# A change to a kernel

A Trainium2 kernel in Tile for eight cores. Each change is traced through the code before it is run; then its result is given, and at the end why.

## The inputs

From the reference program:

~~~python
kernel_name = 'mk_sandwich_d1_jaxref_r4_60825c'
~~~

The reference program's inputs, by name, type and shape, before any split over the cores:

~~~text
L0_attn_hidden_states: bfloat16 [4, 1024, 512]
L0_attn_Wq: bfloat16 [2048, 512]
L0_attn_bq: bfloat16 [2048]
L0_attn_Wk: bfloat16 [512, 512]
L0_attn_bk: bfloat16 [512]
L0_attn_Wv: bfloat16 [512, 512]
L0_attn_bv: bfloat16 [512]
L0_attn_Wo: bfloat16 [512, 2048]
L0_ffn_gate_w: bfloat16 [32, 512]
L0_ffn_bias_corr: bfloat16 [32]
L0_ffn_up_w: bfloat16 [32, 256, 512]
L0_ffn_down_w: bfloat16 [32, 512, 256]
L0_ffn_shared_up_w: bfloat16 [1024, 512]
L0_ffn_shared_down_w: bfloat16 [512, 1024]
~~~

## The kernel

This version passes the check below.

~~~python
import contextlib
import numpy as np
import concourse.bass as bass
import concourse.tile as tile
from concourse import mybir
from concourse.libnrt import PhysicalAddress, get_dma_mask_from_physical, logical_to_physical_core_id
F = mybir.dt.float32
B = mybir.dt.bfloat16
U32 = mybir.dt.uint32
A = mybir.AluOpType
AF = mybir.ActivationFunctionType
X = mybir.AxisListType.X
PSUM = bass.MemoryType.PSUM
POOL = mybir.EngineType.Pool
GROUPS = [list(range(8))]
PAD = -(2.0 ** 99)
HIT = -(2.0 ** 100)
def input_shard_spec():
    c8 = ("core_a", "core_b", "hbm")
    return {
        "L0_attn_hidden_states": (("core_a", "core_b"), "hbm", None),
        "L0_attn_Wq": (c8, None),
        "L0_attn_Wk": (c8, None),
        "L0_attn_Wv": (c8, None),
        "L0_attn_Wo": (None, c8),
        "L0_ffn_up_w": (c8, None, None),
        "L0_ffn_down_w": (c8, None, None),
        "L0_ffn_shared_up_w": (c8, None),
        "L0_ffn_shared_down_w": (None, c8),
    }
def _phys(arm, rank):
    return logical_to_physical_core_id(arm.logical - arm.logical % 8 + rank)
def _mask(arm, src, dst):
    return get_dma_mask_from_physical(_phys(arm, src), _phys(arm, dst))
def _send(cc, arm, dst_rank, out_ap, in_ap, sem):
    pa = PhysicalAddress.from_phys(_phys(arm, dst_rank))
    cc.remote_dma(out_ap, in_ap, remote_sem=sem, pid=pa.pnc, routing_id=pa.rid,
                  dma_engine_mask=_mask(arm, arm.logical % 8, dst_rank))
def _constants():
    p = np.arange(128)
    e, rt = p // 32, p % 32
    c = {}
    c["ident"] = np.eye(128)
    c["tri"] = (p[:, None] <= p[None, :])
    same = e[:, None] == e[None, :]
    c["pre"] = same & (rt[:, None] < rt[None, :])
    c["inc"] = same & (rt[:, None] <= rt[None, :])
    c["iota"] = np.tile(np.arange(256)[None, :], (128, 1))
    c["row"] = 128 * rt[:, None]
    cb = np.concatenate([np.asarray(v, np.float32) for v in c.values()], 1)
    cols, off = {}, 0
    for k, v in c.items():
        cols[k] = (off, v.shape[1])
        off += v.shape[1]
    f = {}
    f["slot"] = p[:, None] + 128 * np.arange(2)[None, :]
    f["trash"] = 3968.0 + p[:, None] + 128 * (np.arange(8)[None, :] % 2)
    cf = np.concatenate([np.asarray(v, np.float32) for v in f.values()], 1)
    off = 0
    for k, v in f.items():
        cols[k] = (off, v.shape[1])
        off += v.shape[1]
    return cb, cf, cols
def kernel(tc, ins, outs):
    import ml_dtypes
    nc = tc.nc
    V = nc.vector
    i = {k[3:]: v[tuple(slice(None) for _ in v.shape)] for k, v in ins.items()}
    out = outs[0][:, :, :]
    xin = i["attn_hidden_states"]
    cb_, cf_, ccol = _constants()
    ctb = nc.inline_tensor(cb_.astype(ml_dtypes.bfloat16), name="ctb")
    ctf = nc.inline_tensor(cf_, name="ctf")
    xg = nc.dram_tensor("xg", [4096, 512], B)
    dense = nc.dram_tensor("dense", [4096 + 256, 512], B)
    with contextlib.ExitStack() as st:
        sb = st.enter_context(tc.tile_pool(name="sb", bufs=1))
        wk = st.enter_context(tc.tile_pool(name="wk", bufs=2))
        ps = st.enter_context(tc.tile_pool(name="ps", bufs=1, space=PSUM))
        def trp():
            return ps.tile([128, 8, 128], B, name="tr", tag="mm", bufs=4)
        def mmp(shape):
            return ps.tile(shape, F, name="mm", tag="mm", bufs=4)
        def pair(which):
            return ps.tile([128, 2, 512], F, name="pr" + which, tag="pr" + which)
        def after(dma, ins):
            tc.add_manual_dep(dma.ins, ins.ins.name,
                              mybir.DependencyInfo(mybir.DependencyClass.Sync, mybir.DependencyReason.DATA),
                              reason="the send takes the DMA engines first")
        def transpose8(blocks, dst, eng):
            tp = trp()
            for n, b_ in enumerate(blocks):
                nc.tensor.transpose(tp[:, n, :], b_, ident)
            n = len(blocks)
            if eng == "a":
                nc.scalar.copy(dst, tp[:, 0:n, :])
            else:
                V.tensor_copy(dst, tp[:, 0:n, :])
        nc.scalar.preload_act_table_set("natural_log_exp_and_others")
        x = sb.tile([128, 4, 512], B, name="x")
        cst = sb.tile([128, cb_.shape[1]], B, name="cst")
        csf = sb.tile([128, cf_.shape[1]], F, name="csf")
        early = sb.tile([128, 16384], B, name="early", tag="FIN")
        def part_of(o, cnt, pat=None, **kw):
            ap = early[:, o:o + cnt]
            return ap.rearrange(pat, **kw) if pat else ap
        xnT = part_of(0, 2048, "p (a f) -> p a f", a=4)
        wkvn = part_of(2048, 1024, "p (n f) -> p n f", n=2)
        wkvs = part_of(3072, 512)
        wkv = part_of(6144, 4096, "p (r f) -> p r f", r=8)
        wqs = part_of(10240, 1024)
        won = part_of(11264, 1024, "p (a f) -> p a f", a=4)
        sun = part_of(12288, 512)
        sdn = part_of(12800, 512, "p (a f) -> p a f", a=4)
        wqn = part_of(13312, 1024, "p (a f) -> p a f", a=2)
        xT = part_of(14336, 2048, "p (t a f) -> p t a f", t=4, a=4)
        eun = sb.tile([128, 4, 2, 512], B, name="eun", tag="HS")
        edn = sb.tile([128, 4, 4, 256], B, name="edn", tag="YE")
        ld = nc.sync.dma_start
        la = nc.scalar.dma_start
        ld(out=cst[:, 0:128], in_=ctb[:, 0:128])
        for n, name in enumerate(("attn_Wk", "attn_Wv")):
            la(out=wkvn[0:64, n, :], in_=i[name])
        for t in range(4):
            ld(out=x[:, t, :], in_=xin[0, t * 128:(t + 1) * 128, :])
        ld(out=wqn, in_=i["attn_Wq"].rearrange("(h p) c -> p h c", p=128))
        gwn = sb.tile([32, 512], B, name="gwn")
        la(out=gwn[:], in_=i["ffn_gate_w"])
        brow = sb.tile([2, 1024], B, name="brow")
        V.memset(brow[:, 0:512], 1.0)
        bqn = sb.tile([16, 128], B, name="bqn")
        gbr = sb.tile([1, 32], B, name="gbr")
        nc.gpsimd.dma_start(out=brow[0:1, 0:512], in_=i["attn_bk"].unsqueeze(0))
        nc.gpsimd.dma_start(out=brow[0:1, 512:1024], in_=i["attn_bv"].unsqueeze(0))
        ld(out=won, in_=i["attn_Wo"].rearrange("(o p) e -> p o e", p=128))
        ld(out=sun, in_=i["ffn_shared_up_w"])
        ld(out=sdn, in_=i["ffn_shared_down_w"].rearrange("(o p) e -> p o e", p=128))
        nc.gpsimd.dma_start(out=bqn[:], in_=i["attn_bq"].rearrange("(h d) -> h d", d=128))
        nc.gpsimd.dma_start(out=gbr[:], in_=i["ffn_bias_corr"].unsqueeze(0))
        ld(out=cst[:, 128:], in_=ctb[:, 128:])
        ld(out=csf[:], in_=ctf[:])
        zero = sb.tile([128, 544], B, name="zero")
        nc.gpsimd.memset(zero[:], 0.0)
        def C(name):
            o, n = ccol[name]
            return (csf if name in ("slot", "trash") else cst)[:, o:o + n]
        ident = C("ident")
        iota = C("iota")
        ones = sb.tile([128, 128], B, name="ones")
        V.memset(ones[:], 1.0)
        def const(v, name):
            t_ = sb.tile([128, 1], F, name=name)
            V.memset(t_[:], v)
            return t_
        eps5, eps6, neg1, one = const(1e-5, "eps5"), const(1e-6, "eps6"), const(-1.0, "neg1"), const(1.0, "one")
        def ln_stats(src, name, mv=None):
            s6 = wk.tile([128, 6], F, name=name + "6", tag="s6")
            V.bn_stats(s6[:], src)
            if mv is None:
                mv = wk.tile([128, 2], F, name=name + "mv", tag="mv")[:]
            V.bn_aggr(mv, s6[:])
            rs = wk.tile([128, 1], F, name=name + "rs", tag="rs", bufs=4)
            nc.scalar.activation(rs[:], mv[:, 1:2], AF.Ln, bias=eps5[:])
            nc.scalar.activation(rs[:], rs[:], AF.Exp, scale=-0.5)
            return mv, rs
        st.enter_context(tc.manual_schedule(engines={mybir.EngineType.PE, mybir.EngineType.Activation, mybir.EngineType.DVE, POOL}))
        xn = sb.tile([128, 4, 512], B, name="xn", tag="N")
        mvx = sb.tile([128, 4, 2], F, name="mvx")
        big = sb.tile([128, 16384], B, name="big", tag="BIG")
        sqT = big[:, 0:8192].rearrange("p (h f) -> p h f", h=16)
        wqT = big[:, 8192:16384].rearrange("p (h c f) -> p h c f", h=16, c=4)
        wqd = big[:, 8192:16384].rearrange("p (r f) -> p r f", r=8)
        def xn_turn(t, eng):
            transpose8([xn[:, t, cc * 128:cc * 128 + 128] for cc in range(4)], xnT[:, :, t * 128:t * 128 + 128], eng)
        tp = trp()
        for n in range(2):
            for cc in range(4):
                nc.tensor.transpose(tp[:, n * 4 + cc, 0:64], wkvn[0:64, n, cc * 128:cc * 128 + 128], ident[0:64, 0:64])
        nc.scalar.copy(wkvs.rearrange("p (a f) -> p a f", a=8), tp[:, :, 0:64])
        with tc.collective(replica_groups=GROUPS, shared_outs=[wkv], sems=1, stream="wkv") as cc_:
            (s0,) = cc_.sems
            inc = cc_.remote_dma_broadcast_einops(wkv, wkvs, remote_sem=s0, repeat="R p f -> S p R f")
            cc_.wait_inc(s0, inc, acquire=[wkv])
        def ln1(t):
            _, rs = ln_stats(x[:, t, :], f"l1{t}", mvx[:, t, :])
            return lambda: V.tensor_scalar(xn[:, t, :], x[:, t, :], mvx[:, t, 0:1], rs[:], A.subtract, A.mult)
        turn = [ln1(0), ln1(1)]
        turn[0]()
        turn[1]()
        transpose8([wqn[:, h, cc * 128:cc * 128 + 128] for h in range(2) for cc in range(4)],
                   wqs.rearrange("p (h f) -> p h f", f=128), "a")
        with tc.collective(replica_groups=GROUPS, shared_outs=[wqd], sems=1, stream="wq") as cc_:
            (s0,) = cc_.sems
            inc = cc_.remote_dma_broadcast_einops(wqd, wqs, remote_sem=s0, repeat="R p f -> S p R f")
            wq_sent = cc_.last_trigger
            cc_.wait_inc(s0, inc, acquire=[wqd])
        after(ld(out=eun[:], in_=i["ffn_up_w"].rearrange("e (h p) d -> p e h d", p=128)), wq_sent)
        after(ld(out=edn[:], in_=i["ffn_down_w"].rearrange("e (o p) h -> p e o h", p=128)), wq_sent)
        turn = [ln1(2), ln1(3)]
        turn[0]()
        turn[1]()
        xn_turn(0, "a")
        xn_turn(1, "a")
        gwp = trp()
        for cc in range(4):
            nc.tensor.transpose(gwp[:, cc, 0:32], gwn[:, cc * 128:cc * 128 + 128], ident[0:32, 0:32])
        gwT = sb.tile([128, 4, 32], B, name="gwT")
        V.tensor_copy(gwT[:], gwp[:, 0:4, 0:32])
        bvp = mmp([128, 512])
        nc.tensor.matmul(bvp[:], lhsT=ones[0:1, :], rhs=brow[0:1, 512:1024], start=True, stop=True)
        bvb = sb.tile([128, 4, 128], F, name="bvb")
        nc.scalar.copy(bvb[:].rearrange("p g e -> p (g e)"), bvp[:])
        bqp = trp()
        nc.tensor.transpose(bqp[:, 0, 0:16], bqn[:], ident[0:16, 0:16])
        bq = sb.tile([128, 16], F, name="bq")
        bq1 = sb.tile([128, 16], F, name="bq1")
        V.tensor_copy(bq[:], bqp[:, 0, 0:16])
        V.tensor_scalar(bq1[:], bq[:], 1.0, None, A.add)
        xn_turn(2, "a")
        xn_turn(3, "v")
        wonp = sb.tile([128, 2, 4, 128], B, name="wonp")
        for a in range(2):
            for hh in range(2):
                for c in range(2):
                    nc.gpsimd.tensor_copy(wonp[:, a, :, 64 * c + 32 * hh:64 * c + 32 * hh + 32],
                                          won[:, :, 128 * hh + 64 * a + 32 * c:128 * hh + 64 * a + 32 * c + 32])
        def wkvT(n, cc):
            return wkv[:, :, n * 256 + cc * 64:n * 256 + cc * 64 + 64]
        sk = sb.tile([128, 4, 512], B, name="sk", tag="S")
        vx = sb.tile([128, 4, 4, 129], B, name="vx", tag="T")
        nc.gpsimd.memset(vx[:, :, :, 128:129], 1.0)
        for t in range(4):
            kp = mmp([128, 512])
            for cc in range(4):
                nc.tensor.matmul(kp[:], lhsT=xnT[:, cc, t * 128:t * 128 + 128], rhs=wkvT(0, cc), start=cc == 0, stop=False)
            nc.tensor.matmul(kp[:], lhsT=ones[0:2, :], rhs=brow[:, 0:512], start=False, stop=True)
            ek = wk.tile([128, 512], B, name="ek", tag="em")
            nc.scalar.activation(ek[:], kp[:], AF.Exp, bias=neg1[:])
            V.scalar_tensor_tensor(out=sk[:, t, :], in0=ek[:], scalar=1.0, in1=kp[:], op0=A.min, op1=A.max)
            vp = mmp([128, 512])
            for cc in range(4):
                nc.tensor.matmul(vp[:], lhsT=xnT[:, cc, t * 128:t * 128 + 128], rhs=wkvT(1, cc), start=cc == 0, stop=cc == 3)
            V.tensor_tensor(vx[:, t, :, 0:128], vp[:].rearrange("p (g e) -> p g e", g=4), bvb[:], A.add)
        def woT(h):
            return wst[:, h // 2, (h % 2) * 512:(h % 2) * 512 + 512]
        def wg(h):
            return wst[:, h // 2, 1024 + (h % 2) * 64:1024 + (h % 2) * 64 + 64]
        def suT(hb, cc):
            return sst[:, hb, cc * 128:cc * 128 + 128]
        def sdT(hb):
            return sst[:, hb, 512:1024]
        kv = sb.tile([128, 4, 129], B, name="kv")
        ksb = sb.tile([128, 4, 32], B, name="ksb")
        def qhead(h):
            qp = mmp([128, 512])
            for cc in range(4):
                nc.tensor.matmul(qp[:], lhsT=wqT[:, h, cc, :], rhs=xnT[:, cc, :], start=cc == 0, stop=cc == 3)
            eq = wk.tile([128, 512], B, name="eq", tag="eq", bufs=3)
            nc.scalar.activation(eq[:], qp[:], AF.Exp, bias=bq[:, h:h + 1])
            em = wk.tile([128, 512], B, name="em", tag="em")
            V.tensor_scalar(em[:], eq[:], 1.0, None, A.min)
            V.scalar_tensor_tensor(out=sqT[:, h, :], in0=qp[:], scalar=bq1[:, h:h + 1], in1=em[:], op0=A.add, op1=A.max)
        rr = {}
        def norm(j):
            np_ = pair("n")[:, 0, :]
            for q4 in range(4):
                nc.tensor.matmul(np_[32 * q4:32 * q4 + 32, :], lhsT=ksb[:, j // 2, :], rhs=sqT[:, 2 * j + q4 % 2, :],
                                 start=True, stop=True, tile_position=(0, 32 * q4))
            r = rr[j] = wk.tile([128, 512], F, name="r", tag="r")
            nc.scalar.activation(r[:], np_, AF.Ln, bias=eps6[:])
            nc.scalar.activation(r[:], r[:], AF.Exp, scale=-1.0)
        def attend(j):
            ap_ = pair("a")
            for a in range(2):
                for q4 in range(4):
                    c0 = 64 * a + 32 * (q4 // 2)
                    nc.tensor.matmul(ap_[32 * q4:32 * q4 + 32, a, :], lhsT=kv[:, j // 2, c0:c0 + 32], rhs=sqT[:, 2 * j + q4 % 2, :],
                                     start=True, stop=True, tile_position=(0, 32 * q4))
            V.tensor_tensor(sqT[:, 2 * j:2 * j + 2, :], ap_[:], rr[j][:].unsqueeze(1).broadcast_to([128, 2, 512]), A.mult)
        zps = {}
        def proj(t, heads=range(16)):
            if t not in zps:
                zps[t] = (mmp([128, 512])[:], mmp([128, 64])[:]) if t == 0 else (lambda q: (q[:, 0, :], q[:, 1, 0:64]))(pair("na"[t % 2]))
            z, lz = zps[t]
            for h in heads:
                at = sqT[:, h, t * 128:t * 128 + 128]
                nc.tensor.matmul(z, lhsT=at, rhs=woT(h), start=h == 0, stop=h == 15)
                nc.tensor.matmul(lz, lhsT=at, rhs=wg(h), start=h == 0, stop=h == 15)
        gbg = sb.tile([128, 2, 32], F, name="gbg")
        gb, ngs = gbg[:, 0, :], gbg[:, 1, :]
        lx = sb.tile([128, 4, 32], F, name="lx")
        def gate_terms():
            gbp = mmp([128, 2, 32])
            nc.tensor.matmul(gbp[:, 0, :], lhsT=ones[0:1, :], rhs=gbr[:], start=True, stop=True)
            for cc in range(4):
                nc.tensor.matmul(gbp[:, 1, :], lhsT=ones[:], rhs=gwT[:, cc, :], start=cc == 0, stop=cc == 3)
            V.tensor_copy(gb, gbp[:, 0, :])
            V.tensor_scalar(ngs, gbp[:, 1, :], -1.0, None, A.mult)
            lxp = mmp([128, 4, 32])
            for t in range(4):
                for cc in range(4):
                    nc.tensor.matmul(lxp[:, t, :], lhsT=xT[:, t, cc, :], rhs=gwT[:, cc, :], start=cc == 0, stop=cc == 3)
            V.tensor_copy(lx[:], lxp[:])
        qhead(0)
        qhead(1)
        kvs = sb.tile([128, 516], B, name="kvs")
        for g2 in range(2):
            kvp = mmp([128, 2, 129])
            for gg in range(2):
                g = g2 * 2 + gg
                for t in range(4):
                    nc.tensor.matmul(kvp[:, gg, :], lhsT=sk[:, t, g * 128:g * 128 + 128], rhs=vx[:, t, g, :], start=t == 0, stop=t == 3)
            if g2:
                V.tensor_copy(kvs[:, g2 * 258:g2 * 258 + 258], kvp[:].rearrange("p g e -> p (g e)"))
            else:
                nc.scalar.copy(kvs[:, g2 * 258:g2 * 258 + 258], kvp[:].rearrange("p g e -> p (g e)"))
        kvr = sb.tile([128, 516], B, name="kvr")
        with tc.collective(replica_groups=GROUPS, shared_outs=[kvr[:]], sems=1, stream="kv") as cc_:
            (s0,) = cc_.sems
            for arm in tc.SwitchCoreId([POOL], n=128):
                r_ = arm.logical % 8
                _send(cc_, arm, r_ ^ 1, kvr[:], kvs[:], s0)
                cc_.wait_inc(s0, _mask(arm, r_ ^ 1, r_).bit_count(), acquire=[kvr[:]])
        wst = sb.tile([128, 8, 1152], B, name="wst", tag="WO")
        sst = sb.tile([128, 8, 1024], B, name="sst")
        wos = sb.tile([128, 1152], B, name="wos")
        sos = sb.tile([128, 1024], B, name="sos")
        transpose8([wonp[:, h, ob, :] for h in range(2) for ob in range(4)],
                   wos[:, 0:1024].rearrange("p (h f) -> p h f", f=128), "v")
        transpose8([sun[:, cc * 128:cc * 128 + 128] for cc in range(4)] + [sdn[:, ob, :] for ob in range(4)],
                   sos[:].rearrange("p (h f) -> p h f", f=128), "a")
        wgp = mmp([128, 2, 32])
        for h in range(2):
            for ob in range(4):
                nc.tensor.matmul(wgp[:, h, :], lhsT=wonp[:, h, ob, :], rhs=gwT[:, ob, :], start=ob == 0, stop=ob == 3)
        wgo = wos[:, 1024:1152].rearrange("p (h a f) -> p h a f", h=2, a=2)
        V.tensor_copy(wgo[:, :, 0, :], wgp[:])
        V.tensor_tensor(wgo[:, :, 1, :], wgp[:], wgo[:, :, 0, :], A.subtract)
        with tc.collective(replica_groups=GROUPS, shared_outs=[wst[:]], sems=1, stream="wo") as cc_:
            (s0,) = cc_.sems
            inc = cc_.remote_dma_broadcast_einops(wst[:], wos[:], remote_sem=s0, repeat="R p f -> S p R f")
            cc_.wait_inc(s0, inc, acquire=[wst[:]])
        with tc.collective(replica_groups=GROUPS, shared_outs=[sst[:]], sems=1, stream="sh") as cc_:
            (s0,) = cc_.sems
            inc = cc_.remote_dma_broadcast_einops(sst[:], sos[:], remote_sem=s0, repeat="R p f -> S p R f")
            wo_sent = cc_.last_trigger
            cc_.wait_inc(s0, inc, acquire=[sst[:]])
        dflat = dense[:, :].rearrange("(a b) c -> a (b c)", b=34).rearrange("a (n f) -> a n f", n=32)
        for n in range(4):
            after(ld(out=dflat[:, 8 * n:8 * n + 8, :], in_=zero[:].unsqueeze(1).broadcast_to([128, 8, 544])), wo_sent)
        for j in range(8):
            if j == 1:
                V.tensor_tensor(kv[:].rearrange("p g e -> p (g e)"), kvs[:], kvr[:], A.add)
                V.tensor_copy(ksb[:], kv[:, :, 128:129].broadcast_to([128, 4, 32]))
            if j > 0:
                qhead(2 * j)
                qhead(2 * j + 1)
            if j > 1:
                attend(j - 2)
            if j > 0:
                norm(j - 1)
        for t in (0, 2):
            transpose8([x[:, t + k, cc * 128:cc * 128 + 128] for k in range(2) for cc in range(4)],
                       xT[:, t:t + 2].rearrange("p t a f -> p (t a) f"), "a")
        proj(0, range(0, 4))
        attend(6)
        norm(7)
        gate_terms()
        proj(0, range(4, 10))
        attend(7)
        proj(0, range(10, 14))
        x1 = sb.tile([128, 4, 512], F, name="x1")
        x1n = sb.tile([128, 4, 512], B, name="x1n", tag="S")
        x1T = sb.tile([128, 4, 512], B, name="x1T", tag="T")
        mall = sb.tile([128, 32, 4], B, name="mall")
        wall = sb.tile([128, 32, 4], B, name="wall")
        gsp = sb.tile([128, 4, 12], F, name="gsp")
        mkp = sb.tile([128, 4, 36], F, name="mkp")
        m8 = sb.tile([128, 2, 4, 8], F, name="m8")
        nc.gpsimd.memset(gsp[:], PAD)
        nc.gpsimd.memset(mkp[:], PAD)
        nc.gpsimd.memset(mkp[:, :, 32:33], HIT)
        scp = sb.tile([128, 4, 33], F, name="scp")
        nc.gpsimd.memset(scp[:, :, 32:33], 1e-20)
        cs = sb.tile([128, 4], F, name="cs")
        xgp = xg[:, :].rearrange("(r t p) c -> t r p c", r=8, t=4)
        def norms(t):
            zp, lz = zps[t]
            u = x1[:, t, :]
            s6 = wk.tile([128, 6], F, name=f"s6{t}", tag="s6")
            V.bn_stats(s6[:], zp)
            yield
            mv = wk.tile([128, 2], F, name=f"mv{t}", tag="mva")
            V.bn_aggr(mv[:], s6[:])
            rs = wk.tile([128, 1], F, name=f"rsa{t}", tag="rsa")
            nc.scalar.activation(rs[:], mv[:, 1:2], AF.Ln, bias=eps5[:])
            nc.scalar.activation(rs[:], rs[:], AF.Exp, scale=-0.5)
            yield
            V.scalar_tensor_tensor(out=u, in0=zp, scalar=rs[:], in1=x[:, t, :], op0=A.mult, op1=A.add)
            V.tensor_tensor(cs[:, t:t + 1], mv[:, 0:1], rs[:], A.mult)
            yield
            nmu = wk.tile([128, 1], F, name="nmu", tag="nmu")
            V.scalar_tensor_tensor(out=nmu[:], in0=cs[:, t:t + 1], scalar=-1.0, in1=mvx[:, t, 0:1], op0=A.mult, op1=A.subtract)
            sq = wk.tile([128, 512], B, name="sq", tag="eq", bufs=3)
            rs2 = wk.tile([128, 1], F, name=f"rsb{t}", tag="rsb")
            nc.scalar.activation(sq[:], u, AF.Square, bias=nmu[:], accum_out=rs2[:])
            nc.scalar.activation(rs2[:], rs2[:], AF.Ln, scale=1.0 / 512, bias=eps5[:])
            nc.scalar.activation(rs2[:], rs2[:], AF.Exp, scale=-0.5)
            lg = wk.tile([128, 32], F, name="lg", tag="lg")
            V.scalar_tensor_tensor(out=lg[:], in0=lz[:, 0:32], scalar=rs[:], in1=lx[:, t, :], op0=A.mult, op1=A.add)
            yield
            V.scalar_tensor_tensor(out=lg[:], in0=lz[:, 32:64], scalar=rs[:], in1=lg[:], op0=A.mult, op1=A.add)
            yield
            V.scalar_tensor_tensor(out=lg[:], in0=ngs, scalar=nmu[:], in1=lg[:], op0=A.mult, op1=A.subtract)
            sc = scp[:, t, 0:32]
            nc.scalar.activation(sc, lg[:], AF.Exp, scale=rs2[:])
            nc.scalar.activation(sc, sc, AF.Ln, bias=one[:])
            nc.scalar.activation(sc, sc, AF.Exp, scale=-1.0)
            yield
            nr = wk.tile([128, 1], F, name="nr", tag="nr")
            V.tensor_tensor(nr[:], nmu[:], rs2[:], A.mult)
            nc.scalar.activation(x1n[:, t, :], u, AF.Identity, scale=rs2[:], bias=nr[:])
            yield
        def route(t0):
            tt = slice(t0, t0 + 2)
            sc = scp[:, tt, 0:32]
            scc = wk.tile([128, 2, 32], F, name="scc", tag="scc")
            V.tensor_tensor(scc[:], sc, gb.unsqueeze(1).broadcast_to([128, 2, 32]), A.add)
            yield
            v4 = scc[:].rearrange("p t (g k) -> p (t g) k", k=4)
            mx = wk.tile([128, 16, 2], F, name="mx", tag="mx")
            sm = wk.tile([128, 16, 2], F, name="sm", tag="sm")
            V.tensor_tensor(mx[:], v4[:, :, 0:2], v4[:, :, 2:4], A.max)
            V.tensor_tensor(sm[:], v4[:, :, 0:2], v4[:, :, 2:4], A.add)
            yield
            ga = wk.tile([128, 16], F, name="ga", tag="ga")
            gm = wk.tile([128, 16], F, name="gm", tag="gm")
            V.tensor_tensor(ga[:], mx[:, :, 0], mx[:, :, 1], A.add)
            V.tensor_tensor(gm[:], sm[:, :, 0], sm[:, :, 1], A.max)
            yield
            V.tensor_tensor(gsp[:, tt, 0:8], ga[:].rearrange("p (t g) -> p t g", g=8), gm[:].rearrange("p (t g) -> p t g", g=8), A.max)
            yield
            for t in (t0, t0 + 1):
                V.max(m8[:, 0, t, :], gsp[:, t, :])
            yield
            V.memset(m8[:, 0, tt, 4:8], PAD)
            yield
            gr = wk.tile([128, 2, 12], F, name="gr", tag="gr")
            for t in (t0, t0 + 1):
                V.match_replace(gr[:, t - t0, :], m8[:, 0, t, :], gsp[:, t, :], HIT)
            yield
            for t in (t0, t0 + 1):
                V.scalar_tensor_tensor(out=mkp[:, t, 0:32].rearrange("p (g k) -> p g k", k=4),
                                       in0=gr[:, t - t0, 0:8].unsqueeze(2).broadcast_to([128, 8, 4]), scalar=HIT,
                                       in1=v4[:, 8 * (t - t0):8 * (t - t0) + 8], op0=A.is_equal, op1=A.mult)
            yield
            for t in (t0, t0 + 1):
                V.max(m8[:, 1, t, :], mkp[:, t, :])
            yield
            V.memset(m8[:, 1, tt, 4:8], PAD)
            yield
            mr = wk.tile([128, 2, 36], F, name="mr", tag="mr")
            for t in (t0, t0 + 1):
                V.match_replace(mr[:, t - t0, :], m8[:, 1, t, :], mkp[:, t, :], HIT)
            yield
            w = wk.tile([128, 2, 33], F, name="w", tag="w")
            ss = wk.tile([128, 2, 2], F, name="ss", tag="ss")
            for t in (t0, t0 + 1):
                V.scalar_tensor_tensor(out=w[:, t - t0, :], in0=mr[:, t - t0, 0:33], scalar=HIT, in1=scp[:, t, :],
                                       op0=A.is_equal, op1=A.mult, accum_out=ss[:, t - t0, 0:1])
            V.tensor_scalar(mall[:, :, tt], mr[:, :, 0:32].rearrange("p t e -> p e t"), HIT, None, A.is_equal)
            yield
            V.reciprocal(ss[:, :, 1], ss[:, :, 0])
            yield
            V.scalar_tensor_tensor(out=wall[:, :, tt].rearrange("p e t -> p t e"), in0=w[:, :, 0:32], scalar=2.5,
                                   in1=ss[:, :, 1:2].broadcast_to([128, 2, 32]), op0=A.mult, op1=A.mult)
            yield
        def together(*gens):
            gens = list(gens)
            while gens:
                for g in list(gens):
                    if next(g, gens) is gens:
                        gens.remove(g)
        def zipped(first, second):
            for _ in first:
                next(second, None)
        def spread(cc_, a):
            inc = cc_.remote_dma_broadcast_einops(xgp[a], x1n[:, a, :], remote_sem=cc_.sems[a], repeat="R p f -> S R p f", exact_deps=True)
            cc_.wait_inc(cc_.sems[a], inc, acquire=[xgp[a]])
        euT = sb.tile([128, 4, 2, 4, 128], B, name="euT")
        edT = sb.tile([128, 4, 2, 512], B, name="edT")
        xx = sb.tile([128, 8192], B, name="xx", tag="WO")
        xe = xx[:, 0:4096].rearrange("p (s f) -> p s f", s=8)
        xeT = xx[:, 4096:8192].rearrange("p (e c f) -> p e c f", e=4, c=4)
        hs = sb.tile([128, 8, 512], B, name="hs", tag="HS")
        def blocks(n):
            e = n // 2
            tp = trp()
            if n % 2 == 0:
                src = [eun[:, e, hb, cc * 128:cc * 128 + 128] for hb in range(2) for cc in range(4)]
                dst = euT[:, e, :, :, :].rearrange("p h c f -> p (h c) f")
            else:
                src = [edn[:, e, ob, hb * 128:hb * 128 + 128] for hb in range(2) for ob in range(4)]
                dst = edT[:, e, :, :].rearrange("p h (o f) -> p (h o) f", f=128)
            for k, b_ in enumerate(src):
                nc.tensor.transpose(tp[:, k, :], b_, ident)
            return lambda: nc.scalar.copy(dst, tp[:])
        def share_up(hb):
            up = mmp([128, 512])
            for cc in range(4):
                nc.tensor.matmul(up[:], lhsT=suT(hb, cc), rhs=x1T[:, cc, :], start=cc == 0, stop=cc == 3)
            def done():
                rl = wk.tile([128, 512], B, name="rl2", tag="em")
                nc.scalar.activation(rl[:], up[:], AF.Relu)
                V.scalar_tensor_tensor(out=hs[:, hb, :], in0=up[:], scalar=0.0, in1=rl[:], op0=A.max, op1=A.mult)
            return done
        with tc.collective(replica_groups=GROUPS, shared_outs=[xg[:, :]], sems=4, stream="xg") as cc_:
            proj(0, range(14, 16))
            proj(1)
            together(norms(0))
            spread(cc_, 0)
            proj(2)
            together(norms(1))
            spread(cc_, 1)
            r01 = route(0)
            proj(3)
            zipped(norms(2), r01)
            spread(cc_, 2)
            cp_ = [blocks(n) for n in range(4)]
            zipped(norms(3), r01)
            spread(cc_, 3)
        r23 = route(2)
        for n in range(4):
            cp_[n]()
            if n < 2:
                cp_.append(blocks(4 + n))
        together(r01, r23)
        cwp = mmp([128, 2, 128])
        nc.tensor.matmul(cwp[:, 0, :], lhsT=mall[:].rearrange("p e t -> p (e t)"), rhs=C("tri"), start=True, stop=True)
        nc.tensor.matmul(cwp[:, 1, :], lhsT=wall[:].rearrange("p e t -> p (e t)"), rhs=ident, start=True, stop=True)
        cw = sb.tile([128, 2, 128], B, name="cw")
        V.tensor_copy(cw[:], cwp[:])
        win = sb.tile([128, 2, 128], B, name="win")
        with tc.collective(replica_groups=GROUPS, shared_outs=[win[:]], sems=1, stream="wt") as cc_:
            (s0,) = cc_.sems
            inc = cc_.remote_dma_broadcast_einops(win[:].rearrange("p a f -> p (a f)"), cw[:].rearrange("p a f -> p (a f)"), remote_sem=s0,
                                                  rearrange="R (S e t) f -> S (e R t) f", sizes=dict(e=4, t=4))
            cc_.wait_inc(s0, inc, acquire=[win[:]])
        cin, wsl = win[:, 0, :], win[:, 1, :]
        cpp = mmp([128, 2])
        nc.tensor.matmul(cpp[:, 0:1], lhsT=C("pre"), rhs=cin[:, 127:128], start=True, stop=True)
        nc.tensor.matmul(cpp[:, 1:2], lhsT=C("inc"), rhs=cin[:, 127:128], start=True, stop=True)
        cpi = sb.tile([128, 2], F, name="cpi")
        V.tensor_copy(cpi[:], cpp[:])
        oa = sb.tile([128, 256], B, name="oa")
        oh = sb.tile([128, 256], B, name="oh")
        cpb = sb.tile([128, 128], B, name="cpb")
        nc.scalar.activation(cpb[:], ones[:], AF.Copy, scale=cpi[:, 0:1])
        V.tensor_scalar(oa[:], iota, cpi[:, 1:2], None, A.is_ge)
        V.scalar_tensor_tensor(out=oh[:], in0=iota, scalar=cpi[:, 0:1], in1=oa[:], op0=A.is_ge, op1=A.subtract)
        for n in range(4, 6):
            cp_[n]()
        il = sb.tile([128, 8], F, name="il")
        gidx = sb.tile([128, 8], U32, name="gidx")
        def ohs(s):
            e, hf = s // 2, s % 2
            return oh[32 * e:32 * e + 32, hf * 128:hf * 128 + 128], slice(32 * e, 32 * e + 32)
        part = sb.tile([128, 4, 8, 512], B, name="part", tag="BIG")
        dv = dense[0:4096, :].rearrange("(s t p) c -> t s p c", s=8, t=4)
        fin = early[:].rearrange("p (r f) -> p r f", r=8)
        rs_block = contextlib.ExitStack()
        rs = rs_block.enter_context(tc.collective(replica_groups=GROUPS, shared_outs=[part[:], fin[:, 1:8, :]], sems=8, stream="rs"))
        for e in range(4):
            gp = mmp([128, 2, 129])
            for hf in range(2):
                l_, pr = ohs(2 * e + hf)
                tp_ = (pr.start, 0)
                nc.tensor.matmul(gp[:, hf, 0:128], lhsT=l_, rhs=cin[pr, :], start=True, stop=False, tile_position=tp_)
                nc.tensor.matmul(gp[:, hf, 0:128], lhsT=l_, rhs=cpb[pr, :], start=False, stop=True, tile_position=tp_)
                nc.tensor.matmul(gp[:, hf, 128:129], lhsT=l_, rhs=C("row")[pr, :], start=True, stop=True, tile_position=tp_)
            for hf in range(2):
                s = 2 * e + hf
                j1 = wk.tile([128, 128], B, name="j1", tag="j1")
                V.tensor_scalar(j1[:], gp[:, hf, 0:128], C("slot")[:, hf:hf + 1], 0.0, A.is_le, A.add, accum_out=il[:, s:s + 1])
            s2 = slice(2 * e, 2 * e + 2)
            V.tensor_tensor(gidx[:, s2], il[:, s2], gp[:, :, 128], A.add)
            for s in (2 * e, 2 * e + 1):
                nc.gpsimd.indirect_dma_start(out=xe[:, s, :], out_offset=None, in_=xg[:, :],
                                             in_offset=bass.IndirectOffsetOnAxis(ap=gidx[:, s:s + 1], axis=0))
        gqs = [pair("n"), pair("a")]
        def gq(s):
            return gqs[s // 4][:, s // 2 % 2, s % 2 * 128:s % 2 * 128 + 128]
        for s in range(8):
            l_, pr = ohs(s)
            nc.tensor.matmul(gq(s), lhsT=l_, rhs=wsl[pr, :], start=True, stop=True, tile_position=(pr.start, 0))
        for n in range(6, 8):
            blocks(n)()
        def x1_turn(t):
            transpose8([x1n[:, t, cc * 128:cc * 128 + 128] for cc in range(4)], x1T[:, :, t * 128:t * 128 + 128], "a")
        ws = sb.tile([128, 8], F, name="ws")
        inv = sb.tile([128, 8], F, name="inv")
        sidx = sb.tile([128, 8], U32, name="sidx")
        def weights(e):
            for s in (2 * e, 2 * e + 1):
                j2 = wk.tile([128, 128], F, name="j2", tag="j2")
                V.scalar_tensor_tensor(out=j2[:], in0=iota[:, 0:128], scalar=il[:, s:s + 1], in1=gq(s), op0=A.is_equal, op1=A.mult, accum_out=ws[:, s:s + 1])
        ht = sb.tile([128, 4, 2, 256], B, name="ht", tag="N")
        ye = sb.tile([128, 8, 512], B, name="ye", tag="YE")
        def fetch(e):
            for hf in range(2):
                transpose8([xe[:, e * 2 + hf, cc * 128:cc * 128 + 128] for cc in range(4)],
                           xeT[:, e, :, hf * 128:hf * 128 + 128], "va"[hf])
        def up_e(e):
            hp = mmp([128, 2, 256])
            for hb in range(2):
                for cc in range(4):
                    nc.tensor.matmul(hp[:, hb, :], lhsT=euT[:, e, hb, cc, :], rhs=xeT[:, e, cc, :], start=cc == 0, stop=cc == 3)
            rl = wk.tile([128, 2, 256], B, name="rl", tag="em")
            nc.scalar.activation(rl[:], hp[:], AF.Relu)
            V.scalar_tensor_tensor(out=ht[:, e, :, :], in0=hp[:], scalar=0.0, in1=rl[:], op0=A.max, op1=A.mult)
        def down_e(e):
            yp = pair("na"[e % 2])
            first = None
            for hf in range(2):
                s = e * 2 + hf
                for hb in range(2):
                    nc.tensor.matmul(yp[:, hf, :], lhsT=ht[:, e, hb, hf * 128:hf * 128 + 128], rhs=edT[:, e, hb, :], start=hb == 0, stop=hb == 1)
            for hf in range(2):
                s = e * 2 + hf
                if hf:
                    V.tensor_scalar(ye[:, s, :], yp[:, hf, :], ws[:, s:s + 1], None, A.mult)
                else:
                    nc.scalar.activation(ye[:, s, :], yp[:, hf, :], AF.Copy, scale=ws[:, s:s + 1])
                sc_ = nc.gpsimd.indirect_dma_start(out=dense[:, :], out_offset=bass.IndirectOffsetOnAxis(ap=sidx[:, s:s + 1], axis=0),
                                                   in_=ye[:, s, :], in_offset=None, compute_op=A.add)
                if hf:
                    tc.declare_no_dep(sc_.ins, first.ins, reason="the two halves of an expert hold different tokens")
                first = sc_
        for e in range(4):
            weights(e)
        V.tensor_scalar(inv[:], il[:], 128.0, None, A.is_ge)
        V.tensor_tensor(inv[:], inv[:], C("trash"), A.mult)
        V.tensor_tensor(sidx[:], inv[:], gidx[:], A.add)
        fetch(0)
        x1_turn(0)
        x1_turn(1)
        up_e(0)
        x1_turn(2)
        x1_turn(3)
        fetch(1)
        down_e(0)
        sup = share_up(0)
        up_e(1)
        sup()
        fetch(2)
        down_e(1)
        sup = share_up(1)
        up_e(2)
        sup()
        sup = share_up(2)
        fetch(3)
        down_e(2)
        sup()
        sup = share_up(3)
        up_e(3)
        sup()
        sup = share_up(4)
        down_e(3)
        sup()
        for hb in range(5, 8):
            share_up(hb)()
        sps = []
        def share_down(t):
            sps.append(mmp([128, 512])[:])
            for hb in range(8):
                nc.tensor.matmul(sps[t], lhsT=hs[:, hb, t * 128:t * 128 + 128], rhs=sdT(hb), start=hb == 0, stop=False)
        for t in range(3):
            share_down(t)
        for a in range(4):
            inc = rs.remote_dma_broadcast_einops(part[:, a], dv[a], remote_sem=rs.sems[a], rearrange="R S p f -> S p R f")
            rs.wait_inc(rs.sems[a], inc, acquire=[part[:, a]])
        ov = out.rearrange("b s c -> (b s) c").rearrange("(r t p) c -> t p r c", t=4, p=128)
        for t in range(4):
            if t == 1:
                share_down(3)
            sp = sps[t]
            for r_ in range(8):
                nc.tensor.matmul(sp, lhsT=ident, rhs=part[:, t, r_, :], start=False, stop=r_ == 7)
            mv, rsf = ln_stats(sp, f"l4{t}")
            nm = wk.tile([128, 1], F, name="nm", tag="nm")
            V.tensor_tensor(nm[:], mv[:, 0:1], rsf[:], A.mult)
            zz = wk.tile([128, 512], F, name="zz", tag="r")
            V.scalar_tensor_tensor(out=zz[:], in0=sp, scalar=rsf[:], in1=x1[:, t, :], op0=A.mult, op1=A.add)
            V.scalar_tensor_tensor(out=nm[:], in0=nm[:], scalar=-1.0, in1=cs[:, t:t + 1], op0=A.mult, op1=A.subtract)
            cols = slice(t * 512, t * 512 + 512)
            nc.scalar.activation(fin[:, 0, cols], zz[:], AF.Identity, bias=nm[:])
            for arm in tc.SwitchCoreId([POOL], n=128):
                r_ = arm.logical % 8
                if r_:
                    _send(rs, arm, 0, fin[:, r_, cols], fin[:, 0, cols], rs.sems[4 + t])
                else:
                    if t == 0:
                        rs.wait_entry_barrier(synchronizes=[fin[:, 1:8, :]])
                    rs.wait_inc(rs.sems[4 + t], sum(_mask(arm, k, 0).bit_count() for k in range(1, 8)), acquire=[fin[:, 1:8, cols]])
            for arm in tc.SwitchCoreId([mybir.EngineType.SP], n=128):
                if arm.logical % 8 == 0:
                    nc.sync.dma_start(out=ov[t], in_=fin[:, :, cols])
        rs_block.close()
~~~

## The check

Each version is built for the chip and then run in the instruction-level simulator with its race detector on. The run must end, and the outputs must be finite and agree with the reference within bounds. A version can fail by a data race, a semaphore race, a deadlock, NaN or inf, wrong values, a read of memory that it has not written, or a refusal by the build. The simulator fills memory that was never written with NaN and refuses most reads of bytes that still belong to an earlier tile. Tile gives a tile its slot at its first write; tiles of one tag take their slots in the order in which the code first writes them, while other ready work may be reordered; a deadlock over slots is found when the kernel is built. The race detector takes semaphore waits and drains, with what follows from them, as order. Queue order serves between TensorE's matmuls and transposes, except in the row-tile case below; on another engine it does not order a compute instruction's write after an earlier compute instruction's read, whatever the distance. It also counts as data races, when nothing orders them, two engines on one PSUM bank and 32-partition quadrant, reads included; two matmuls from different row tiles of one tiling mode into one bank and quadrant; and two Pool instructions in which different Q7 cores both read or both write the same 16 partitions, the cores being counted from each operand's start partition. A wait on an engine's compute instruction covers its earlier compute instructions. Most reads of SBUF or PSUM bytes last written under another tensor's name are refused, padding included.

## Change 1, to the kernel above

~~~diff
--- before.py
+++ after.py
@@ -148,6 +148,8 @@
         iota = C("iota")
         ones = sb.tile([128, 128], B, name="ones")
         V.memset(ones[:], 1.0)
+        wu = sb.tile([128, 512], B, name="wu")
+        V.memset(wu[:], 0.0)
         def const(v, name):
             t_ = sb.tile([128, 1], F, name=name)
             V.memset(t_[:], v)
@@ -177,6 +179,11 @@
             for cc in range(4):
                 nc.tensor.transpose(tp[:, n * 4 + cc, 0:64], wkvn[0:64, n, cc * 128:cc * 128 + 128], ident[0:64, 0:64])
         nc.scalar.copy(wkvs.rearrange("p (a f) -> p a f", a=8), tp[:, :, 0:64])
+        def warm(n):
+            wp = pair("n")
+            for _ in range(n):
+                nc.tensor.matmul(wp[:, 0, :], lhsT=ones[:], rhs=wu[:], start=True, stop=True)
+        warm(4)
         with tc.collective(replica_groups=GROUPS, shared_outs=[wkv], sems=1, stream="wkv") as cc_:
             (s0,) = cc_.sems
             inc = cc_.remote_dma_broadcast_einops(wkv, wkvs, remote_sem=s0, repeat="R p f -> S p R f")
@@ -216,6 +223,7 @@
         bq1 = sb.tile([128, 16], F, name="bq1")
         V.tensor_copy(bq[:], bqp[:, 0, 0:16])
         V.tensor_scalar(bq1[:], bq[:], 1.0, None, A.add)
+        warm(2)
         xn_turn(2, "a")
         xn_turn(3, "v")
         wonp = sb.tile([128, 2, 4, 128], B, name="wonp")
@@ -505,6 +513,12 @@
             for k, b_ in enumerate(src):
                 nc.tensor.transpose(tp[:, k, :], b_, ident)
             return lambda: nc.scalar.copy(dst, tp[:])
+        def x1_turn(t, k):
+            tp = trp()
+            for c8 in range(4 * k):
+                nc.tensor.transpose(tp[:, c8, :], x1n[:, t + c8 // 4, c8 % 4 * 128:c8 % 4 * 128 + 128], ident)
+            return lambda: nc.scalar.copy(x1T[:, :, t * 128:(t + k) * 128].rearrange("p c (t f) -> p t c f", t=k),
+                                          tp[:, 0:4 * k, :].rearrange("p (t c) f -> p t c f", t=k))
         def share_up(hb):
             up = mmp([128, 512])
             for cc in range(4):
@@ -526,14 +540,20 @@
             proj(3)
             zipped(norms(2), r01)
             spread(cc_, 2)
-            cp_ = [blocks(n) for n in range(4)]
-            zipped(norms(3), r01)
+            cp_ = [blocks(0)]
+            early_turns = [x1_turn(0, 2), x1_turn(2, 1)]
+            cp_.append(blocks(1))
+            for k, _ in enumerate(norms(3)):
+                next(r01, None)
+                if k == 1:
+                    for done in early_turns:
+                        done()
             spread(cc_, 3)
+            x1_turn(3, 1)()
+        sup = [share_up(0)]
         r23 = route(2)
-        for n in range(4):
-            cp_[n]()
-            if n < 2:
-                cp_.append(blocks(4 + n))
+        cp_[0]()
+        cp_[1]()
         together(r01, r23)
         cwp = mmp([128, 2, 128])
         nc.tensor.matmul(cwp[:, 0, :], lhsT=mall[:].rearrange("p e t -> p (e t)"), rhs=C("tri"), start=True, stop=True)
@@ -546,6 +566,10 @@
             inc = cc_.remote_dma_broadcast_einops(win[:].rearrange("p a f -> p (a f)"), cw[:].rearrange("p a f -> p (a f)"), remote_sem=s0,
                                                   rearrange="R (S e t) f -> S (e R t) f", sizes=dict(e=4, t=4))
             cc_.wait_inc(s0, inc, acquire=[win[:]])
+        sup[0]()
+        cp_ = [blocks(2), blocks(3)]
+        cp_[0]()
+        cp_[1]()
         cin, wsl = win[:, 0, :], win[:, 1, :]
         cpp = mmp([128, 2])
         nc.tensor.matmul(cpp[:, 0:1], lhsT=C("pre"), rhs=cin[:, 127:128], start=True, stop=True)
@@ -558,8 +582,7 @@
         nc.scalar.activation(cpb[:], ones[:], AF.Copy, scale=cpi[:, 0:1])
         V.tensor_scalar(oa[:], iota, cpi[:, 1:2], None, A.is_ge)
         V.scalar_tensor_tensor(out=oh[:], in0=iota, scalar=cpi[:, 0:1], in1=oa[:], op0=A.is_ge, op1=A.subtract)
-        for n in range(4, 6):
-            cp_[n]()
+        sup = [share_up(1)]
         il = sb.tile([128, 8], F, name="il")
         gidx = sb.tile([128, 8], U32, name="gidx")
         def ohs(s):
@@ -569,7 +592,7 @@
         dv = dense[0:4096, :].rearrange("(s t p) c -> t s p c", s=8, t=4)
         fin = early[:].rearrange("p (r f) -> p r f", r=8)
         rs_block = contextlib.ExitStack()
-        rs = rs_block.enter_context(tc.collective(replica_groups=GROUPS, shared_outs=[part[:], fin[:, 1:8, :]], sems=8, stream="rs"))
+        rs = rs_block.enter_context(tc.collective(replica_groups=GROUPS, shared_outs=[part[:], fin[:, 1:8, :]], sems=9, stream="rs"))
         for e in range(4):
             gp = mmp([128, 2, 129])
             for hf in range(2):
@@ -587,16 +610,16 @@
             for s in (2 * e, 2 * e + 1):
                 nc.gpsimd.indirect_dma_start(out=xe[:, s, :], out_offset=None, in_=xg[:, :],
                                              in_offset=bass.IndirectOffsetOnAxis(ap=gidx[:, s:s + 1], axis=0))
+            if e == 0:
+                sup[0]()
         gqs = [pair("n"), pair("a")]
         def gq(s):
             return gqs[s // 4][:, s // 2 % 2, s % 2 * 128:s % 2 * 128 + 128]
         for s in range(8):
             l_, pr = ohs(s)
             nc.tensor.matmul(gq(s), lhsT=l_, rhs=wsl[pr, :], start=True, stop=True, tile_position=(pr.start, 0))
-        for n in range(6, 8):
+        for n in range(4, 8):
             blocks(n)()
-        def x1_turn(t):
-            transpose8([x1n[:, t, cc * 128:cc * 128 + 128] for cc in range(4)], x1T[:, :, t * 128:t * 128 + 128], "a")
         ws = sb.tile([128, 8], F, name="ws")
         inv = sb.tile([128, 8], F, name="inv")
         sidx = sb.tile([128, 8], U32, name="sidx")
@@ -642,32 +665,26 @@
         V.tensor_tensor(inv[:], inv[:], C("trash"), A.mult)
         V.tensor_tensor(sidx[:], inv[:], gidx[:], A.add)
         fetch(0)
-        x1_turn(0)
-        x1_turn(1)
+        sup = share_up(2)
         up_e(0)
-        x1_turn(2)
-        x1_turn(3)
+        sup()
         fetch(1)
         down_e(0)
-        sup = share_up(0)
         up_e(1)
-        sup()
+        sup = share_up(3)
         fetch(2)
         down_e(1)
-        sup = share_up(1)
+        sup()
         up_e(2)
-        sup()
-        sup = share_up(2)
+        sup = share_up(4)
         fetch(3)
         down_e(2)
         sup()
-        sup = share_up(3)
         up_e(3)
-        sup()
-        sup = share_up(4)
+        sup = share_up(5)
         down_e(3)
         sup()
-        for hb in range(5, 8):
+        for hb in range(6, 8):
             share_up(hb)()
         sps = []
         def share_down(t):
@@ -677,7 +694,7 @@
         for t in range(3):
             share_down(t)
         for a in range(4):
-            inc = rs.remote_dma_broadcast_einops(part[:, a], dv[a], remote_sem=rs.sems[a], rearrange="R S p f -> S p R f")
+            inc = rs.remote_dma_broadcast_einops(part[:, a], dv[a], remote_sem=rs.sems[a], rearrange="R S p f -> S p R f", local_sem=rs.sems[8])
             rs.wait_inc(rs.sems[a], inc, acquire=[part[:, a]])
         ov = out.rearrange("b s c -> (b s) c").rearrange("(r t p) c -> t p r c", t=4, p=128)
         for t in range(4):
@@ -705,4 +722,5 @@
             for arm in tc.SwitchCoreId([mybir.EngineType.SP], n=128):
                 if arm.logical % 8 == 0:
                     nc.sync.dma_start(out=ov[t], in_=fin[:, :, cols])
+        rs.wait_inc(rs.sems[8], 4 * nc.gpsimd.remote_dma_broadcast_local_sem_inc, acquire_for_writing=[dense[:, :]], block_collective=True)
         rs_block.close()
~~~

### Trace

1. Diff in order.
- `wu` [128,512] bf16, memset to 0: 1 KiB per partition.
- `warm(n)`: n matmuls into `pair("n")` (tag `prn`); called as `warm(4)` and `warm(2)`.
- `x1_turn(t, k)`: 4k transposes into a `mm` tile, returning an ACT copy into `x1T` (tag `T`).
- xg block: `blocks(0)`, turns of tokens 0-1 and 2, `blocks(1)`, copies inside norms(3), then the turn of token 3.
- `share_up(0)` is issued before `route(2)`; its `sup[0]()` comes after the wt collective, followed by `blocks(2)` and `blocks(3)`.
- `share_up(1)` is issued before the gather loop, finished at e == 0; `blocks(4..7)` follow the `gq` matmuls.
- The expert loop is reordered with `share_up(2..7)`.
- `rs` gets sems=9, a `local_sem`, and a final wait on `rs.sems[8]` for `dense`.

2. Warm matmuls. `lhsT=ones[:]` is [128,128] bf16 and `rhs=wu[:]` is [128,512] bf16; the output is 512 fp32, one bank. Both operands are written by `V.memset` before the first call. Nothing reads `wp`; the next `prn` tile is `norm`'s, written later on PE. Could the repeated writes race? They are all TensorE writes of one full-array tile, and the Trainium skill's PSUM page says matmuls start and complete in program order. Closed.

3. Early turns. `x1_turn(0, 2)` reads x1n tokens 0 and 1, whose last write is the `AF.Identity` in norms(0) and norms(1). `x1_turn(2, 1)` reads token 2, after `zipped(norms(2), r01)` has run norms(2) to its end. `x1_turn(3, 1)()` follows the whole loop over norms(3). The copy destination for t=0, k=2 is `x1T[:, :, 0:256]` viewed p c t f = 128×4×2×128, against the source rearranged p t c f to p c t f with 8 blocks: same shape. `x1T` shares tag `T` with `vx`, whose last reads are the `kvp` matmuls, long before. Closed.

4. `mm` slots, four of them. At the end of the xg block the order is: blocks(0), turn 0-1, turn 2, blocks(1) take four. The two turns are copied at k == 1, so turn 3 and `up` of share_up(0) have slots. `cp_[0]()` and `cp_[1]()` release two more for `cwp` and the rest; the turn of token 3 is also copied at once. blocks(2) and blocks(3) come after `sup[0]()` in the text. The count never needs a fifth live tile here, provided each of those closing copies can run. Whether `sup[0]()` can run is the next question.

5. What does `sup[0]()` write? Its `done` has `V.scalar_tensor_tensor(out=hs[:, hb, :], ...)`. This is the first write of `hs = sb.tile([128, 8, 512], B, name="hs", tag="HS")`. The earlier tile of that tag is `eun = sb.tile([128, 4, 2, 512], B, name="eun", tag="HS")`, in pool `sb` with bufs=1. Each is 4096 elements × 2 bytes = 8192 bytes per partition, one shared slot. Neither declaration is in the diff. So `hs` receives its slot only once every accessor of `eun` is done.

6. Who still reads `eun`? In `blocks(n)`, even n takes `eun[:, e, hb, ...]` with e = n // 2. By hand:
- n=0 reads e=0, before `sup[0]()`.
- n=2 reads e=1: `cp_ = [blocks(2), blocks(3)]`, the line after `sup[0]()`.
- n=4 reads e=2 and n=6 reads e=3: `for n in range(4, 8): blocks(n)()`, after the gather loop and `gq`.

Before the change, `for n in range(6, 8): blocks(n)()` came ahead of the first `sup = share_up(0)` / `sup()`, so every `eun` read preceded the first `hs` write. The change moves that write ahead of three sets of reads.

7. Could the `eun` reads simply run first while DVE waits? PE, Activation, DVE and Pool are under `manual_schedule`, so the written order holds on each engine. DVE stops at the `hs` write. Behind it on DVE stand `V.tensor_copy(cpi[:], cpp[:])`, `oa`, and `V.scalar_tensor_tensor(out=oh[:], ...)`. PE can issue blocks(2), blocks(3) and `cpp`, then share_up(1), then reaches the `gp` matmuls whose `lhsT=l_` is a slice of `oh`. These wait for DVE. blocks(4) and blocks(6) are behind `gp` on PE. The ring is: `hs` write (DVE) needs the release of `eun`; that release needs blocks(6) on PE; blocks(6) stands behind `gp`; `gp` needs `oh`; `oh` stands behind the `hs` write on DVE. Nothing in it can go first. There is no `declare_no_dep` on these tiles, and with bufs=1 there is no second slot.

8. Could the slot instead pass to `hs` early, making the later transposes read an earlier tile's overwritten bytes? Slots are given at first write and only after the previous owner's release, which depends on all accessors; a deadlock over slots is found when the kernel is built. The stall therefore comes before any simulated read.

9. Tag `YE`: `ye` follows `edn`. The last `edn` reader is blocks(7), before `down_e(0)`. This neighbour is in the right order; only `HS` is inverted.

10. Rest. `early_turns` runs at k == 1, and norms yields seven times, so it does run. In the expert part, shares 2, 3, 4 and 5 finish in turn and 6, 7 in the last loop: all eight `hb` are covered. `rs.sems[8]` serves as `local_sem` of four broadcasts, and the wait is `4 * nc.gpsimd.remote_dma_broadcast_local_sem_inc`, matching in count; the builder's rules for it are not printed. None of this is reached.

11. Weighing: the forecast is a deadlock over the `HS` slot, certain on every schedule because each engine involved keeps its written order. The build should find it, at the first write of `hs` in `sup[0]()`. No other fault met earlier was found.

Verdict before the run: it deadlocks (chance of passing: 3 in 100).

### Result

The version deadlocked.

~~~text
concourse.bass_interp.DeadlockException: Deadlock detected!
Tile hs_1067 (needed by I-1410, InstTensorScalarPtr from kernel.py::529) is waiting for a slot of tag 'HS' of pool 'sb' (bufs=1); all of that tag's slots are held by eun_108.
If the tiles on a line above must be live at the same time, raise bufs= for their tag or give some of them another tag.
Core 0, ins I-1435, InstTensorCopy from kernel.py::578 deadlocked waiting for instruction I-1410, InstTensorScalarPtr from kernel.py::529 to start in instruction I-1435
Core 0, ins I-1439, InstActivation from kernel.py::582 deadlocked waiting for instruction I-1435, InstTensorCopy from kernel.py::578 to complete in instruction I-1439
Core 0, ins I-1440, InstTensorScalarPtr from kernel.py::583 deadlocked waiting for instruction I-1435, InstTensorCopy from kernel.py::578 to complete in instruction I-1440
Core 0, ins I-1441, InstTensorScalarPtr from kernel.py::584 deadlocked waiting for instruction I-1435, InstTensorCopy from kernel.py::578 to complete in instruction I-1441
Core 0, ins I-1441, InstTensorScalarPtr from kernel.py::584 deadlocked waiting for instruction I-1440, InstTensorScalarPtr from kernel.py::583 to complete in instruction I-1441
Core 0, ins I-1454, InstMatmult from kernel.py::601 deadlocked waiting for instruction I-1441, InstTensorScalarPtr from kernel.py::584 to complete in instruction I-1454
Core 0, ins I-1455, InstMatmult from kernel.py::602 deadlocked waiting for instruction I-1439, InstActivation from kernel.py::582 to complete in instruction I-1455
Core 0, ins I-1455, InstMatmult from kernel.py::602 deadlocked waiting for instruction I-1441, InstTensorScalarPtr from kernel.py::584 to complete in instruction I-1455
Core 0, ins I-1455, InstMatmult from kernel.py::602 deadlocked waiting for instruction I-1454, InstMatmult from kernel.py::601 to start in instruction I-1455
Core 0, ins I-1456, InstMatmult from kernels/tile_own_75
~~~

## Trying a fix

Steps 5 to 7 hold: I-1410, the `hs` write, waits for `eun_108`; I-1435, I-1441 and I-1454 queue behind it. All even `blocks` must precede it. Separately, `x1_turn` with k=2 copies source order t, c into destination order c, t, mixing blocks; both need c, t.

~~~diff
--- before.py
+++ after.py
@@ -519,5 +519,5 @@
                 nc.tensor.transpose(tp[:, c8, :], x1n[:, t + c8 // 4, c8 % 4 * 128:c8 % 4 * 128 + 128], ident)
             return lambda: nc.scalar.copy(x1T[:, :, t * 128:(t + k) * 128].rearrange("p c (t f) -> p t c f", t=k),
-                                          tp[:, 0:4 * k, :].rearrange("p (t c) f -> p t c f", t=k))
+                                          tp[:, 0:4 * k, :].rearrange("p (t c) f -> p c t f", t=k))
         def share_up(hb):
             up = mmp([128, 512])
@@ -567,8 +567,8 @@
                                                   rearrange="R (S e t) f -> S (e R t) f", sizes=dict(e=4, t=4))
             cc_.wait_inc(s0, inc, acquire=[win[:]])
+        for n in range(2, 8, 2):
+            blocks(n)()
         sup[0]()
-        cp_ = [blocks(2), blocks(3)]
-        cp_[0]()
-        cp_[1]()
+        blocks(3)()
         cin, wsl = win[:, 0, :], win[:, 1, :]
         cpp = mmp([128, 2])
@@ -619,5 +619,5 @@
             l_, pr = ohs(s)
             nc.tensor.matmul(gq(s), lhsT=l_, rhs=wsl[pr, :], start=True, stop=True, tile_position=(pr.start, 0))
-        for n in range(4, 8):
+        for n in range(5, 8, 2):
             blocks(n)()
         ws = sb.tile([128, 8], F, name="ws")
~~~

Blocks 2, 4 and 6 now end the reads of `eun` before `hs` is first written, and none needs that write. `share_up(0)` holds one `mm` slot while each block copies at once, so four suffice; blocks 5 and 7 still precede `ye`. No space is added. The copy now pairs equal shapes. The remaining risk is the new `local_sem` with its final blocking wait, whose rules are not printed. Chance of passing: 82 in 100.

The patched version gave wrong values.

~~~text
AssertionError: relative error 4.806893e-01 > 2e-2
assert 0.4806893376795906 < 0.02
~~~

### A second try, on top of the first

The run shows the deadlock gone: the order given to the `HS` slot is right. The new fault comes from the first try itself, whose claim about `x1_turn` was wrong. The message gives only the relative error 4.806893e-01 against 2e-2 and names no line. The copy's destination is viewed in the order p t c f, as step 3 says, and the change's source view matched it. The first try turned that source into p c t f. For k=2 the source then runs block 0, 4, 1, 5, 2, 6, 3, 7, while the destination asks for 0 to 7, so six of the eight blocks of tokens 0 and 1 land in wrong places of `x1T`. For k=1 both orders agree. All eight `share_up` use `x1T`. The repair restores the source order p t c f.

~~~diff
--- before.py
+++ after.py
@@ -519,5 +519,5 @@
                 nc.tensor.transpose(tp[:, c8, :], x1n[:, t + c8 // 4, c8 % 4 * 128:c8 % 4 * 128 + 128], ident)
             return lambda: nc.scalar.copy(x1T[:, :, t * 128:(t + k) * 128].rearrange("p c (t f) -> p t c f", t=k),
-                                          tp[:, 0:4 * k, :].rearrange("p (t c) f -> p c t f", t=k))
+                                          tp[:, 0:4 * k, :].rearrange("p (t c) f -> p t c f", t=k))
         def share_up(hb):
             up = mmp([128, 512])
~~~

Block 4 times t plus c again lands at chunk c of its token, in the same shape on both sides, so the shared expert reads the right activations. The even blocks still precede the first `hs` write, and the last run met no deadlock or race before its comparison of values. No tile or instruction is added. What remains is a second source of wrong values that this error hid, which recounting the shares and blocks does not suggest. Chance of passing: 93 in 100.

The patched version passed the check.

The run confirms both the order of the even `blocks` before the first `hs` write and the restored view; the patched version was not run on a chip. It cures the fault. It gives up finishing `share_up(0)` before `blocks(2)` and the place of `blocks(4)` and `blocks(6)` after `gq`. "as step 3 says" is false: step 3 names p c t f. The first try's "now pairs equal shapes" is false: 2×4 met 4×2.

## Why change 1 failed

The rule that decides the case is in the code: `hs` and `eun` share tag "HS" with bufs=1, so the first `hs` write waits for every read of `eun`. Before the change, all those reads, `blocks(6)` last, stood ahead of the first `share_up(0)` finish. After it, `blocks(4)` and `blocks(6)` stand on PE behind the `gp` matmuls, which need `oh`, and `oh` stands on DVE behind the `hs` write, so neither side can go first. The wrong values had another rule, broken only by the first try: a copy pairs elements in the order of its two views, so both views need the same order of dimensions.

On a chip. The build stops while the instructions are being ordered, so no program exists and nothing reaches a chip.

The trace in hindsight. The forecast was right. Steps 5 to 7 decided it, and they hold. Step 3 misreads the views of the early copy: the diff rearranges `x1T` with "p c (t f) -> p t c f" and `tp` with "p (t c) f -> p t c f", so for t=0, k=2 both sides are p t c f, 128×2×4×128, and neither is p c t f. The shapes do agree, and the deadlock does not depend on these views, but the first try altered the source view alone and got wrong values. Step 4's count of `mm` slots holds. Step 10 left the builder's rules for `local_sem` open; the patched version keeps that code and passed the check.

To carry over. When a change moves the first write of a tile earlier, list every remaining read of the older tile of its tag, and follow each engine's written order to see whether any of those reads stands behind that write. Before altering one view of a copy, read the other view from the code itself.
